# A change to a kernel

A Trainium2 kernel in Tile for eight cores. Each change is traced through the code before it is run; then its result is given, and at the end why.

## The inputs

From the reference program:

~~~python
kernel_name = 'mk_adaln_d1_jaxref_r8_43ea11'
~~~

The reference program's inputs, by name, type and shape, before any split over the cores:

~~~text
L0_attn_x: bfloat16 [4, 512, 256]
L0_attn_wq: bfloat16 [256, 256]
L0_attn_wk: bfloat16 [256, 64]
L0_attn_wv: bfloat16 [256, 64]
L0_attn_wo: bfloat16 [256, 256]
L0_ffn_gate_w: bfloat16 [16, 256]
L0_ffn_expert_up_w: bfloat16 [16, 352, 256]
L0_ffn_expert_down_w: bfloat16 [16, 256, 176]
L0_ffn_shared_up_w: bfloat16 [704, 256]
L0_ffn_shared_down_w: bfloat16 [256, 352]
L0_c: bfloat16 [4, 256]
L0_wmod: bfloat16 [256, 1536]
~~~

## The kernel

This version passes the check below.

~~~python
import contextlib
import math
import ml_dtypes
import numpy as np
import concourse.bass as bass
from concourse import mybir
from concourse.kernels.custom_comms.operand import get_peer_info
from concourse.libnrt import PhysicalAddress, logical_to_physical_core_id
ACT = mybir.ActivationFunctionType
ALU = mybir.AluOpType
AX = mybir.AxisListType
BF = mybir.dt.bfloat16
F32 = mybir.dt.float32
REPEAT = 2
GROUPS = [list(range(8))]
def input_shard_spec():
    return {
        "L0_attn_x": (("core_a", "core_b"), None, None),
        "L0_c": (("core_a", "core_b"), None),
    }
def _tables():
    f = np.arange(64)[None, :]
    p = np.arange(128)[:, None]
    masks = np.stack([2 * f + j >= p for j in range(2)]).astype(np.float32)
    ident = np.eye(128, dtype=np.float32)
    ones8 = np.zeros((128, 4, 32), np.float32)
    for i in range(4):
        ones8[:, i, 8 * i : 8 * i + 8] = 1
    key = np.arange(256)[None, :]
    caps = np.stack([np.where(key <= 2 * p + j, 3.3e38, -3.3e38) for j in range(2)]).astype(np.float32)
    b = ml_dtypes.bfloat16
    return masks.astype(b), ident.astype(b), ones8.reshape(128, 128).astype(b), caps.astype(b)
def kernel(tc, ins, outs):
    nc = tc.nc
    out = outs[0]
    x, c = ins["L0_attn_x"], ins["L0_c"]
    wq, wk, wv, wo = (ins["L0_attn_" + n] for n in ("wq", "wk", "wv", "wo"))
    gate_w, eu, ed = ins["L0_ffn_gate_w"], ins["L0_ffn_expert_up_w"], ins["L0_ffn_expert_down_w"]
    su, sd, wmod = ins["L0_ffn_shared_up_w"], ins["L0_ffn_shared_down_w"], ins["L0_wmod"]
    np_mask, np_id, np_ones8, np_cap = _tables()
    d_mask, d_id = nc.inline_tensor(np_mask, name="t_mask"), nc.inline_tensor(np_id, name="t_id")
    d_ones8 = nc.inline_tensor(np_ones8, name="t_ones")
    d_cap = nc.inline_tensor(np_cap, name="t_cap")
    with (
        tc.sbuf_pool(name="w", bufs=1) as w,
        tc.sbuf_pool(name="st", bufs=4) as st,
        tc.sbuf_pool(name="pp", bufs=8) as pp,
        tc.tile_pool(name="dp", bufs=1, space=bass.MemoryType.DRAM) as dp,
        tc.psum_pool(name="ps", bufs=3) as ps,
        tc.psum_pool(name="pm", bufs=2) as pm,
        contextlib.ExitStack() as es,
    ):
        ET = mybir.EngineType
        es.enter_context(tc.manual_schedule(engines={ET.PE, ET.Activation, ET.DVE, ET.Pool, ET.SP}))
        def S():
            return ps.tile([128, 2, 512], F32, name="s")
        def M(dt=F32):
            return pm.tile([128, 512 if dt == F32 else 1024], dt, name="m")
        xa = w.tile([128, 4, 256], BF, name="xa")
        xv = x[0].rearrange("(k p) d -> p k d", p=128)
        cT = w.tile([128, 2], BF, name="cT")
        wm = w.tile([128, 2, 1536], BF, name="wm")
        wmv = wmod[:, :].rearrange("(k p) n -> p k n", p=128)
        ident = w.tile([128, 128], BF, name="ident")
        ones8 = w.tile([128, 4, 32], BF, name="ones8")
        wqs = w.tile([128, 2, 288], BF, name="wqs")
        nc.vector.memzero(wqs[:, :, 256:288])
        wks = w.tile([128, 2, 64], BF, name="wks")
        wkp = w.tile([128, 2, 8, 32], BF, name="wkp")
        wvs = w.tile([128, 2, 64], BF, name="wvs")
        wos = w.tile([128, 2, 256], BF, name="wos")
        wog = w.tile([128, 2, 256], BF, name="wog")
        mask = w.tile([128, 64], BF, name="mask")
        cap = w.tile([128, 256], BF, name="cap")
        xo = w.tile([128, 2, 256], BF, name="xo")
        wdT = w.tile([128, 9, 256], BF, name="wdT")
        cwB = w.tile([128, 2, 22, 128], BF, name="cwB")
        edt = cwB[0:48].rearrange("p q c n -> p (q c n)")[:, 0:4096].unsqueeze(1)
        gwT = w.tile([128, 2, 16], BF, name="gwT")
        suT = w.tile([128, 2, 704], BF, name="suT")
        euT = w.tile([128, 2, 5632], BF, name="euT")
        edT = w.tile([128, 1, 4096], BF, name="edT")
        nc.sync.dma_start(out=xa[:, 0:2], in_=xv[:, 0:2])
        nc.scalar.dma_start(out=cT[:], in_=c[0].rearrange("(k p) -> p k", p=128))
        nc.gpsimd.dma_start(out=ident[:], in_=d_id[:, :])
        nc.gpsimd.dma_start(out=ones8[:].rearrange("p a b -> p (a b)"), in_=d_ones8[:, :])
        nc.sync.dma_start(out=xa[:, 2:4], in_=xv[:, 2:4])
        nc.scalar.dma_start(out=wm[:, :, 0:512], in_=wmv[:, :, 0:512])
        nc.sync.dma_start(out=wks[:], in_=wk[:, :].rearrange("(k p) n -> p k n", p=128))
        nc.sync.dma_start(out=wqs[:, :, 0:256], in_=wq[:, :].rearrange("(k p) n -> p k n", p=128))
        nc.sync.dma_start(out=wvs[:], in_=wv[:, :].rearrange("(k p) n -> p k n", p=128))
        j = nc.sync.partition_id() % 2
        nc.sync.dma_start(out=mask[:], in_=d_mask[bass.ds(j, 1)].squeeze(0))
        nc.sync.dma_start(out=xo[:], in_=x[0].rearrange("(t p two) d -> two p t d", two=2, p=128)[bass.ds(j, 1)].squeeze(0))
        nc.sync.dma_start(out=wm[:, :, 512:1536], in_=wmv[:, :, 512:1536])
        nc.sync.dma_start(out=wos[:], in_=wo[:, :].rearrange("(k p) n -> p k n", p=128))
        nc.sync.dma_start(out=cap[:], in_=d_cap[bass.ds(j, 1)].squeeze(0))
        nc.sync.dma_start_transpose(out=gwT[:], in_=gate_w[:, :])
        nc.sync.dma_start_transpose(out=suT[:], in_=su[:, :])
        nc.sync.dma_start_transpose(out=euT[:], in_=eu[:, :, :].flatten_outer_dims())
        nc.sync.dma_start_transpose(out=edT[:], in_=ed[:, :, :].flatten_outer_dims()[:, 0:128])
        nc.sync.dma_start_transpose(out=wdT[:, 6:8], in_=sd[:, 0:256])
        nc.sync.dma_start_transpose(out=wdT[0:96, 8:9], in_=sd[:, 256:352])
        nc.sync.dma_start_transpose(out=edt, in_=ed[:, :, :].flatten_outer_dims()[:, 128:176])
        tails = edt[:, 0].rearrange("p (h e d) -> p h e d", h=2, e=8)
        packed = wdT[:, 0:6].rearrange("p (h c) d -> p h c d", h=2)
        for e in range(8):
            r0 = e * 48
            while r0 < e * 48 + 48:
                r1 = min(e * 48 + 48, (r0 // 128 + 1) * 128)
                n = r1 - r0
                nc.sync.dma_start(
                    out=packed[r0 % 128 : r0 % 128 + n, :, r0 // 128], in_=tails[r0 - e * 48 : r1 - e * 48, :, e]
                )
                r0 = r1
        warm = w.tile([128, 512], BF, name="warm")
        nc.vector.memzero(warm[:])
        dum = w.tile([128, 2], F32, name="dum")
        nc.scalar.activation(dum[:], warm[:, 0:2], ACT.Exp)
        nc.vector.memzero(wkp[:])
        ebase = w.tile([128, 16], F32, name="ebase")
        mhalf = w.tile([128, 4], F32, name="mhalf")
        onec = w.tile([128, 1], BF, name="onec")
        nc.gpsimd.memset(onec[:], 1.0)
        gs = w.tile([128, 2, 8], F32, name="gs")
        cwb = w.tile([128, 2, 128], BF, name="cwb")
        nc.gpsimd.memset(mhalf[:], -0.5)
        nc.gpsimd.memset(ebase[:], math.e)
        nc.gpsimd.memset(gs[:], -1e30)
        nc.gpsimd.memset(cwb[:], 0.0)
        vpad = w.tile([128, 4, 8, 160], BF, name="vpad")
        nc.vector.memzero(vpad[:, 0:2].rearrange("p k g c -> p (k g c)").bitcast(F32))
        nc.gpsimd.memset(vpad[:, 2:4].rearrange("p k g c -> p (k g c)").bitcast(F32), 0.0)
        pw = M()
        def dummies(n):
            for _ in range(n):
                nc.tensor.matmul(pw[:], lhsT=warm[:, 0:128], rhs=warm[:], start=True, stop=True)
        dummies(11)
        jpe = nc.tensor.partition_id() % 2
        sc = w.tile([128, 2], F32, name="sc")
        nc.scalar.activation(sc[:], cT[:], ACT.Exp, scale=-1.0)
        scb = w.tile([128, 2, 128], BF, name="scb")
        scv = w.tile([128, 2], BF, name="scv")
        def silu_c():
            nc.vector.tensor_scalar_add(sc[:], sc[:], 1.0)
            yield
            nc.vector.reciprocal(sc[:], sc[:])
            yield
            nc.vector.tensor_mul(scv[:], sc[:], cT[:])
            yield
        mods = w.tile([128, 8], F32, name="mods")
        def mod_mm(m0):
            p = M()
            for a in range(2):
                for dc in range(2):
                    for k in range(2):
                        o = (m0 + a) * 256 + dc * 128
                        nc.tensor.matmul(
                            p[:, 2 * a + dc : 2 * a + dc + 1], lhsT=wm[:, k, o : o + 128], rhs=scv[:, k : k + 1],
                            start=(k == 0), stop=(k == 1),
                        )
            return p
        def mod_evac(dst, p):
            nc.vector.tensor_copy(dst[:, 0:2], p[:, 0:2])
            nc.vector.tensor_scalar_add(dst[:, 2:4], p[:, 2:4], 1.0)
        def ln_stats(src, n, more=lambda: None):
            stt = st.tile([128, n, 6], F32, name="lnst")
            agg = st.tile([128, n, 2], F32, name="lnag")
            for b in range(n):
                nc.vector.bn_stats(out=stt[:, b], in_=src[:, b])
            more()
            for b in range(n):
                nc.vector.bn_aggr(out=agg[:, b], in_=stt[:, b])
            more()
            rs = st.tile([128, n], F32, name="lnrs")
            nc.vector.tensor_scalar_add(rs[:], agg[:, :, 1], 1e-5)
            nc.gpsimd.tensor_tensor(rs[:], rs[:], mhalf[:, 0:n], op=ALU.pow)
            return agg, rs
        def ln_norm(dst, src, n, agg, rs):
            for b in range(n):
                nc.vector.tensor_scalar(
                    dst[:, b], src[:, b], agg[:, b, 0:1], rs[:, b : b + 1], op0=ALU.subtract, op1=ALU.mult
                )
        xn = w.tile([128, 4, 256], BF, name="xn")
        hT = w.tile([128, 2, 256, 2], BF, name="hT")
        hflat = hT[:].rearrange("p c f two -> p c (f two)")
        QT = w.tile([128, 2, 2, 4, 128], BF, name="QT")
        KT = w.tile([128, 2, 512], BF, name="KT")
        def h_transpose(hf):
            if hf == 0:
                pt = ps.tile([128, 2, 1024], BF, name="s")
            else:
                pt = M(BF)[:].rearrange("p (c n) -> p c n", c=2)
            for dc in range(2):
                for kb in range(2):
                    nc.tensor.transpose(
                        pt[:, dc, kb * 128 : (kb + 1) * 128],
                        xn[:, 2 * hf + kb, dc * 128 : (dc + 1) * 128], ident[:],
                    )
            return pt
        def h_evac(hf, pt, dc, eng):
            o, i = hflat[:, dc, hf * 256 : (hf + 1) * 256], pt[:, dc, 0:256]
            if eng == "v":
                nc.vector.tensor_scalar(o, i, mods[:, 2 + dc : 3 + dc], mods[:, dc : dc + 1], op0=ALU.mult, op1=ALU.add)
            else:
                nc.scalar.activation(o, i, ACT.Identity, scale=mods[:, 2 + dc : 3 + dc], bias=mods[:, dc : dc + 1])
        def qk_mm(hf, t):
            p = S()
            for k in range(2):
                nc.tensor.matmul(
                    p[0:128, 1, 0:256], lhsT=wkp[:, k, 4 * t : 4 * t + 4].rearrange("p g d -> p (g d)")[:, 0:128],
                    rhs=hflat[:, k, hf * 256 : (hf + 1) * 256], start=(k == 0), stop=(k == 1),
                )
            for i in range(4):
                o = t * 128 + i * 8
                for k in range(2):
                    nc.tensor.matmul(
                        p[0:128, 0, i * 128 : (i + 1) * 128], lhsT=wqs[:, k, o : o + 128],
                        rhs=hT[:, k, hf * 128 : (hf + 1) * 128, bass.ds(jpe, 1)].squeeze(2),
                        start=(k == 0), stop=(k == 1),
                    )
            return p
        def kB_mm():
            p = M()
            for t in range(2):
                for k in range(2):
                    nc.tensor.matmul(
                        p[0:128, t * 256 : (t + 1) * 256],
                        lhsT=wkp[:, k, 4 * t : 4 * t + 4].rearrange("p g d -> p (g d)")[:, 0:128],
                        rhs=hflat[:, k, 256:512], start=(k == 0), stop=(k == 1),
                    )
            return lambda: nc.vector.tensor_copy(KT[0:128, :, 256:512], p[0:128].rearrange("p (t n) -> p t n", t=2))
        def qB_mm(t):
            p = M()
            for i in range(4):
                o = t * 128 + i * 8
                for k in range(2):
                    nc.tensor.matmul(
                        p[0:128, i * 128 : (i + 1) * 128], lhsT=wqs[:, k, o : o + 128],
                        rhs=hT[:, k, 128:256, bass.ds(jpe, 1)].squeeze(2), start=(k == 0), stop=(k == 1),
                    )
            return lambda: nc.vector.tensor_copy(QT[0:128, 1, t].rearrange("p i q -> p (i q)"), p[0:128])
        def k_evac(hf, t, p):
            nc.vector.tensor_copy(KT[0:128, t, hf * 256 : (hf + 1) * 256], p[0:128, 1, 0:256])
        def q_evac(hf, t, p, eng):
            f = nc.vector.tensor_copy if eng == "v" else nc.scalar.copy
            f(QT[0:128, hf, t].rearrange("p i q -> p (i q)"), p[0:128, 0])
        def v_mm(hf):
            pv = M()
            for kb in range(2):
                for k in range(2):
                    nc.tensor.matmul(
                        pv[:, kb * 64 : (kb + 1) * 64],
                        lhsT=hflat[:, k, (2 * hf + kb) * 128 : (2 * hf + kb + 1) * 128], rhs=wvs[:, k],
                        start=(k == 0), stop=(k == 1),
                    )
            return pv
        def v_evac(hf, pv):
            vc = st.tile([128, 16, 8], BF, name="vc")
            nc.vector.tensor_copy(vc[:].rearrange("p a d -> p (a d)"), pv[:, 0:128])
            nc.gpsimd.tensor_copy(
                vpad[:, 2 * hf : 2 * hf + 2].rearrange("p k g (i c) -> p (k g) i c", c=40)[:, :, :, 0:8],
                vc[:].unsqueeze(2).broadcast_to((128, 16, 4, 8)),
            )
        scale = 1.0 / math.sqrt(8)
        yT = w.tile([128, 2, 2, 128], BF, name="yT")
        def scores(hf, t, kb, mid, pre):
            nq = 64 if kb == 2 * hf + 1 else 128
            ss = []
            for rp in range(2):
                s = S()
                ss.append(s)
            for _ in range(REPEAT if nq == 128 else 1):
                for r in range(4):
                    nc.tensor.matmul(
                        ss[r // 2][:, r % 2, 0 : 4 * nq], lhsT=KT[32 * r : 32 * r + 32, t, kb * 128 : (kb + 1) * 128],
                        rhs=QT[32 * r : 32 * r + 32, hf, t, :, 128 - nq : 128], start=True, stop=True,
                    )
            if pre is not None:
                pre()
            res = []
            for rp in range(2):
                P = pp.tile([128, 2, 512], BF, name="P")
                nc.scalar.activation(P[:, :, 0 : 4 * nq], ss[rp][:, :, 0 : 4 * nq], ACT.Exp, scale=scale)
                if kb >= 2 * hf:
                    pd = P[:, :, 0 : 4 * nq].rearrange("p c (h q) -> p c h q", q=nq)[:, :, :, 0:64]
                    nc.vector.tensor_tensor(
                        pd, pd, mask[:].unsqueeze(1).unsqueeze(1).broadcast_to((128, 2, 4, 64)), op=ALU.mult
                    )
                res.append(P)
                if rp == 0 and mid is not None:
                    mid()
            return res
        def pv(hf, t, kb, Ps, nd, first, last):
            nq = 64 if kb == 2 * hf + 1 else 128
            for i in range(4):
                for a in range(2):
                    for r in range(4):
                        lhsT = vpad[:, kb, 4 * t + r, 32 * i : 32 * i + 32] if a == 0 else ones8[:, i]
                        nc.tensor.matmul(
                            nd[32 * r : 32 * r + 32, a * 256 + 128 - nq : a * 256 + 128], lhsT=lhsT,
                            rhs=Ps[r // 2][:, r % 2, i * nq : (i + 1) * nq],
                            start=(first and i == 0 and a == 0), stop=(last and i == 3),
                            tile_position=(0, 32 * r), skip_group_check=True,
                        )
        stray = w.tile([128, 4, 128], BF, name="stray")
        safe = w.tile([1, 2], mybir.dt.int32, name="safe")
        def check_range(hf):
            pk = M()
            for t in range(2):
                nc.tensor.matmul(pk[0:1, 0:128], lhsT=onec[:], rhs=stray[:, 2 * hf + t], start=(t == 0), stop=(t == 1))
            cnt = st.tile([1, 1], F32, name="cnt")
            nc.vector.tensor_reduce(cnt[:], pk[0:1, 0:128], axis=AX.X, op=ALU.add)
            nc.vector.tensor_scalar(safe[:, hf : hf + 1], cnt[:], 0.0, None, op0=ALU.is_equal)
        def load_ok(hf):
            return nc.values_load(
                safe[:, hf : hf + 1], min_val=0, max_val=1,
                skip_runtime_bounds_check_because="a comparison result, 0 or 1",
            )
        yrow = w.tile([128, 2, 128], BF, name="yrow")
        def safe_attention(hf, ok, more=None):
            nk = 256 * (hf + 1)
            with tc.If(ok < 1, preferred_fallthrough_block=True):
                b0 = M()
                b1 = M() if hf else b0
                sc0 = b0[:, 0:nk]
                pt = b1[:, 256 : 256 + nk // 2].bitcast(BF)
                py = b1[:, 240:248] if hf else b0[:, 400:408]
                with tc.For_i(0, 4) as i:
                    qi = st.tile([128, 2, 128], BF, name="f_q")
                    nc.vector.tensor_copy(qi[:], QT[:, hf, :, bass.ds(i, 1)].squeeze(2))
                    for t in range(2):
                        for r in range(4):
                            nc.tensor.matmul(
                                sc0, lhsT=qi[32 * r : 32 * r + 32, t],
                                rhs=KT[32 * r : 32 * r + 32, t, 0:nk], start=True, stop=True,
                            )
                            sm = st.tile([128, 512], F32, name="f_s")
                            nc.vector.tensor_tensor(sm[:, nk - 256 : nk], sc0[:, nk - 256 : nk], cap[:], op=ALU.min)
                            if hf:
                                nc.vector.tensor_copy(sm[:, 0:256], sc0[:, 0:256])
                            mx = st.tile([128, 1], F32, name="f_m")
                            nc.vector.tensor_reduce(mx[:], sm[:, 0:nk], axis=AX.X, op=ALU.max)
                            nc.vector.tensor_scalar(sm[:, 0:nk], sm[:, 0:nk], mx[:], scale, op0=ALU.subtract, op1=ALU.mult)
                            pr = st.tile([128, 512], BF, name="f_p")
                            nc.gpsimd.tensor_tensor(
                                pr[:, 0:nk], ebase[:, 0:1].broadcast_to((128, nk)), sm[:, 0:nk], op=ALU.pow
                            )
                            dn = st.tile([128, 1], F32, name="f_d")
                            nc.vector.tensor_reduce(dn[:], pr[:, 0:nk], axis=AX.X, op=ALU.add)
                            nc.vector.reciprocal(dn[:], dn[:])
                            for kb in range(nk // 128):
                                nc.tensor.transpose(
                                    pt[:, kb * 128 : (kb + 1) * 128], pr[:, kb * 128 : (kb + 1) * 128], ident[:]
                                )
                            pT = st.tile([128, 512], BF, name="f_pt")
                            nc.vector.tensor_copy(pT[:, 0:nk], pt[:, 0:nk])
                            for kb in range(nk // 128):
                                nc.tensor.matmul(
                                    py, lhsT=pT[:, kb * 128 : (kb + 1) * 128], rhs=vpad[:, kb, 4 * t + r, 0:8],
                                    start=(kb == 0), stop=(kb == nk // 128 - 1),
                                )
                            nc.vector.tensor_scalar(
                                yrow[:, t, bass.ds(32 * r + 8 * i, 8)], py, dn[:], None, op0=ALU.mult
                            )
                for t in range(2):
                    nc.tensor.transpose(pt[:, t * 128 : (t + 1) * 128], yrow[:, t], ident[:])
                nc.vector.tensor_copy(yT[:, :, hf], pt[:, 0:256].rearrange("p (t n) -> p t n", t=2))
                if more is not None:
                    more()
        def normalize(hf, t, nd):
            rec = st.tile([128, 128], F32, name="rec")
            nc.vector.reciprocal(rec[:], nd[:, 256:384])
            nc.vector.tensor_mul(yT[:, t, hf], nd[:, 0:128], rec[:])
            clip = st.tile([128, 128], F32, name="clip")
            def in_range():
                eng = nc.vector if (hf, t) == (1, 1) else nc.gpsimd
                eng.tensor_scalar(clip[:], rec[:], 1e20, 1e-25, op0=ALU.min, op1=ALU.max)
                eng.tensor_tensor(stray[:, 2 * hf + t], clip[:], rec[:], op=ALU.subtract)
            state["chk"].append(in_range)
        steps = []
        for hf in range(2):
            for t in range(2):
                kbs = [0, 1] if hf == 0 else [2, 3, 0, 1]
                for n, kb in enumerate(kbs):
                    steps.append((hf, t, kb, n == 0, n == len(kbs) - 1))
        state = {"pend": [], "nd": None, "chk": []}
        def range_ops():
            while state["chk"]:
                state["chk"].pop(0)()
        def flush_pv(keep):
            while len(state["pend"]) > keep:
                hf, t, kb, first, last, Ps = state["pend"].pop(0)
                if first:
                    state["nd"] = M()
                pv(hf, t, kb, Ps, state["nd"], first, last)
                if last:
                    normalize(hf, t, state["nd"])
        def att_step(n, mid=None, pre=None, lag=2):
            hf, t, kb, first, last = steps[n]
            state["pend"].append((hf, t, kb, first, last, scores(hf, t, kb, mid, pre)))
            flush_pv(lag)
        mods2 = w.tile([128, 4], F32, name="mods2")
        grow = w.tile([128, 2, 256], F32, name="grow")
        gtl = w.tile([128, 2, 16, 48], BF, name="gtl")
        utl = w.tile([128, 2, 16, 48], BF, name="utl")
        sel = w.tile([128, 22 * 128], BF, name="sel")
        def prep_mods():
            mod_evac(mods2, mod_mm(3))
        def prep_row(a):
            m = (2, 5)[a]
            pg = M()
            for k in range(2):
                nc.tensor.matmul(
                    pg[:, 0:256], lhsT=scb[:, k], rhs=wm[:, k, m * 256 : (m + 1) * 256], start=(k == 0), stop=(k == 1)
                )
            g = st.tile([128, 256], F32, name="gfl")
            gsg = st.tile([128, 256], F32, name="gsg")
            gab = st.tile([128, 256], F32, name="gab")
            if a:
                nc.scalar.copy(g[:], pg[:, 0:256])
            else:
                nc.vector.tensor_copy(g[:], pg[:, 0:256])
            yield
            nc.vector.tensor_scalar(gsg[:], g[:], 0.0, 2.0, op0=ALU.is_ge, op1=ALU.mult)
            nc.vector.scalar_tensor_tensor(gab[:], g[:], -1.0, g[:], op0=ALU.mult, op1=ALU.max)
            nc.vector.tensor_scalar_max(gab[:], gab[:], 0.25)
            nc.vector.scalar_tensor_tensor(grow[:, a], gsg[:], 1.0, gab[:], op0=ALU.subtract, op1=ALU.mult)
        def prep_pool():
            nc.gpsimd.tensor_copy(
                sel[:, 0:2048].rearrange("p (e n) -> p e n", n=128), ident[:, 0:16].unsqueeze(2).broadcast_to((128, 16, 128))
            )
            nc.gpsimd.tensor_copy(
                sel[:, 2048:2816].rearrange("p (e n) -> p e n", n=48), ident[:, 0:16].unsqueeze(2).broadcast_to((128, 16, 48))
            )
        def prep_tails(k):
            euv = euT[:].rearrange("p k (e i) -> p k e i", e=16)
            nc.gpsimd.tensor_copy(gtl[:, k], euv[:, k, :, 128:176])
            nc.gpsimd.tensor_copy(utl[:, k], euv[:, k, :, 304:352])
        def prep_wo():
            nc.gpsimd.tensor_tensor(wog[:], wos[:], grow[:, 0].unsqueeze(1).broadcast_to((128, 2, 256)), op=ALU.mult)
        gtf, utf = gtl[:].rearrange("p k e i -> p k (e i)"), utl[:].rearrange("p k e i -> p k (e i)")
        x2 = w.tile([128, 2, 256], F32, name="x2")
        xn2 = w.tile([128, 2, 256], BF, name="xn2")
        h2T = w.tile([128, 2, 2, 128], BF, name="h2T")
        cwT = w.tile([128, 2, 128], BF, name="cwT")
        cwD = [dp.tile([16, 128], BF, name=f"cwD{q}") for q in range(2)]
        def spread_main(q):
            nc.sync.dma_start(out=cwD[q][:], in_=cwT[0:16, q])
            for a in (0, 8):
                nc.sync.dma_start(
                    out=cwB[:, q, a : a + 8].rearrange("p a b -> p (a b)"),
                    in_=cwD[q][a : a + 8].rearrange("a b -> (a b)").unsqueeze(0).broadcast_to((128, 1024)),
                )
        def post(q):
            po = M()
            for t in range(2):
                nc.tensor.matmul(po[:, 0:256], lhsT=yT[:, t, q], rhs=wog[:, t], start=(t == 0), stop=(t == 1))
            yield
            nc.vector.tensor_add(x2[:, q], po[:, 0:256], xo[:, q])
            yield
            yield
            stt = st.tile([128, 6], F32, name="lnst2")
            agg = st.tile([128, 2], F32, name="lnag2")
            rs = st.tile([128, 1], F32, name="lnrs2")
            nc.vector.bn_stats(out=stt[:], in_=x2[:, q])
            yield
            nc.vector.bn_aggr(out=agg[:], in_=stt[:])
            yield
            nc.vector.tensor_scalar_add(rs[:], agg[:, 1:2], 1e-5)
            nc.gpsimd.tensor_tensor(rs[:], rs[:], mhalf[:, 0:1], op=ALU.pow)
            yield
            nc.vector.tensor_scalar(xn2[:, q], x2[:, q], agg[:, 0:1], rs[:], op0=ALU.subtract, op1=ALU.mult)
            yield
            pt = M(BF)
            for dc in range(2):
                nc.tensor.transpose(pt[:, dc * 128 : (dc + 1) * 128], xn2[:, q, dc * 128 : (dc + 1) * 128], ident[:])
            yield
            for dc in range(2):
                nc.vector.tensor_scalar(
                    h2T[:, q, dc], pt[:, dc * 128 : (dc + 1) * 128], mods2[:, 2 + dc : 3 + dc], mods2[:, dc : dc + 1],
                    op0=ALU.mult, op1=ALU.add,
                )
            yield
        def gate_a(q):
            pl = M()
            for dc in range(2):
                nc.tensor.matmul(pl[:, 0:16], lhsT=h2T[:, q, dc], rhs=gwT[:, dc], start=(dc == 0), stop=(dc == 1))
            return pl
        def gate_x(q, pl):
            lg = pl[:, 0:16]
            mx = st.tile([128, 1], F32, name="mx")
            nc.vector.tensor_reduce(mx[:], lg, axis=AX.X, op=ALU.max)
            lm = st.tile([128, 16], F32, name="lm")
            nc.vector.tensor_scalar(lm[:], lg, mx[:], None, op0=ALU.subtract)
            ex = st.tile([128, 16], F32, name="ex")
            nc.gpsimd.tensor_tensor(ex[:], ebase[:], lm[:], op=ALU.pow)
            return lm, ex
        def gate_b(q, lm, ex):
            nc.vector.tensor_reduce(gs[:, q, 0:4], lm[:].rearrange("p (g e) -> p g e", g=4), axis=AX.X, op=ALU.max)
            yield
            m8 = st.tile([128, 8], F32, name="m8")
            gr = st.tile([128, 8], F32, name="gr")
            nc.vector.max(m8[:], gs[:, q])
            nc.vector.memset(m8[:, 2:8], 1.0)
            yield
            nc.vector.match_replace(gr[:], m8[:], gs[:, q], 2.0)
            yield
            nc.vector.tensor_scalar(gr[:, 0:4], gr[:, 0:4], 2.0, -1e30, op0=ALU.not_equal, op1=ALU.mult)
            yield
            msk = st.tile([128, 16], F32, name="msk")
            nc.vector.tensor_tensor(
                msk[:].rearrange("p (g e) -> p g e", g=4), gr[:, 0:4].unsqueeze(2).broadcast_to((128, 4, 4)),
                lm[:].rearrange("p (g e) -> p g e", g=4), op=ALU.add,
            )
            yield
            e8 = st.tile([128, 8], F32, name="e8")
            er = st.tile([128, 16], F32, name="er")
            nc.vector.max(e8[:], msk[:])
            nc.vector.memset(e8[:, 4:8], 1.0)
            yield
            nc.vector.match_replace(er[:], e8[:], msk[:], 2.0)
            yield
            sm = st.tile([128, 1], F32, name="sm")
            nc.vector.tensor_reduce(sm[:], ex[:], axis=AX.X, op=ALU.add)
            cw = st.tile([128, 16], F32, name="cw")
            ws = st.tile([128, 1], F32, name="ws")
            nc.vector.scalar_tensor_tensor(
                cw[:], er[:], 2.0, ex[:], op0=ALU.is_equal, op1=ALU.mult, accum_out=ws[:]
            )
            yield
            yield
            nc.vector.scalar_tensor_tensor(ws[:], sm[:], 1e-20, ws[:], op0=ALU.mult, op1=ALU.add)
            yield
            nc.vector.reciprocal(ws[:], ws[:])
            yield
            nc.vector.tensor_scalar(cwb[:, q, 0:16], cw[:], ws[:], None, op0=ALU.mult)
            yield
        def gate_c(q):
            pc = M(BF)
            nc.tensor.transpose(pc[:, 0:128], cwb[:, q], ident[:])
            return lambda: nc.vector.tensor_copy(cwT[:, q], pc[:, 0:128])
        def spread(q, c0, vec=False):
            n = min(8, 22 - c0)
            pb = S()
            for cc in range(n):
                o = (c0 + cc) * 128
                nc.tensor.matmul(
                    pb[:, cc // 4, (cc % 4) * 128 : (cc % 4 + 1) * 128], lhsT=sel[:, o : o + 128], rhs=cwT[:, q],
                    start=True, stop=True,
                )
            (nc.vector.tensor_copy if vec else nc.scalar.copy)(
                cwB[:, q, c0 : c0 + n].rearrange("p a b -> p (a b)"), pb[:].rearrange("p a b -> p (a b)")[:, 0 : n * 128]
            )
        shared = [(suT, cc * 128, suT, 352 + cc * 128, wdT[: 96 if cc == 2 else 128, 6 + cc], None) for cc in range(3)]
        main = [(euT, e * 352, euT, e * 352 + 176, edT[:, 0, e * 256 : (e + 1) * 256], e) for e in range(16)]
        tail = [(gtf, cc * 128, utf, cc * 128, wdT[:, cc], 16 + cc) for cc in range(6)]
        order = [shared[2]] + shared[0:2] + main + tail
        groups = [order[0:1]] + [order[a : a + 4] for a in range(1, 25, 4)]
        mine = w.tile([128, 2, 256], BF, name="mine")
        avs, late = {}, {}
        def up(q, n, via_act=False):
            g = groups[n]
            m = 96 if len(g) == 1 else 128
            gu = S()
            for b, ch in enumerate(g):
                for a in range(2):
                    for k in range(2):
                        src, o = ch[2 * a], ch[2 * a + 1]
                        po = a * 256 + (b % 2) * 128
                        nc.tensor.matmul(
                            gu[0:m, b // 2, po : po + 128], lhsT=src[:, k, o : o + m], rhs=h2T[:, q, k],
                            start=(k == 0), stop=(k == 1),
                        )
            sg = pp.tile([128, 4, 128], BF, name="sg")
            if (q, n) not in avs:
                avs[q, n] = pp.tile([128, 4, 128], BF, name="av", bufs=14)
            av = avs[q, n]
            nb = len(g)
            hb = (nb + 1) // 2
            wd = min(nb, 2) * 128
            sgv = sg[:].rearrange("p (h b) t -> p h (b t)", h=2)
            avv = av[:].rearrange("p (h b) t -> p h (b t)", h=2)
            nc.scalar.activation(sgv[0:m, 0:hb, 0:wd], gu[0:m, 0:hb, 0:wd], ACT.Silu)
            uv = gu[0:m, 0:hb, 256 : 256 + wd]
            if via_act:
                ub = pp.tile([128, 4, 128], BF, name="ub")
                uv = ub[:].rearrange("p (h b) t -> p h (b t)", h=2)[0:m, 0:hb, 0:wd]
                nc.scalar.copy(uv, gu[0:m, 0:hb, 256 : 256 + wd])
            late[q, n] = lambda: nc.vector.tensor_mul(avv[0:m, 0:hb, 0:wd], sgv[0:m, 0:hb, 0:wd], uv)
        def gated(q, n):
            late[q, n]()
        def weigh(q, n, eng):
            g, av = groups[n], avs[q, n]
            rt = [b for b in range(len(g)) if g[b][5] is not None]
            if rt:
                b0, c0 = rt[0], g[rt[0]][5]
                eng.tensor_tensor(
                    av[:, b0 : len(g)], av[:, b0 : len(g)], cwB[:, q, c0 : c0 + len(rt)], op=ALU.mult
                )
        accs = {}
        def down(q, n, stop=False, cols=slice(0, 256)):
            if q not in accs:
                accs[q] = M()
            g = groups[n]
            m = 96 if len(g) == 1 else 128
            for b, ch in enumerate(g):
                nc.tensor.matmul(
                    accs[q][:, cols], lhsT=avs[q, n][0:m, b], rhs=ch[4][0:m, cols],
                    start=(n == 0 and b == 0), stop=(stop and b == 3), skip_group_check=True,
                )
        def finish(q, cols=slice(0, 256)):
            yq = st.tile([128, 256], F32, name="yq")
            nc.vector.tensor_mul(yq[:, cols], accs[q][:, cols], grow[:, 1, cols])
            nc.vector.tensor_add(mine[:, q, cols], yq[:, cols], x2[:, q, cols])
        got = [w.tile([128, 8, 256], BF, name=f"got{q}") for q in range(2)]
        def collect(q):
            ov = out[:, :, :].rearrange("b (t p two) d -> t p b two d", two=2, t=2)[q]
            recv = cc.sems[q]
            for arm in tc.SwitchCoreId([mybir.EngineType.Pool], n=128):
                rank = arm.logical % 8
                cores = [
                    PhysicalAddress.from_phys(
                        logical_to_physical_core_id(arm.logical - rank + r, arm.node_id_4), node_id=arm.node_id_4
                    )
                    for r in range(8)
                ]
                if rank:
                    peer = get_peer_info(cores[rank], cores[0])
                    cc.remote_dma(
                        got[q][:, rank], mine[:, q], remote_sem=recv, pid=peer.peer_pid,
                        routing_id=peer.peer_routing_id, dma_engine_mask=peer.peer_dma_mask,
                    )
                else:
                    total = sum(get_peer_info(cores[r], cores[0]).peer_dma_mask.bit_count() for r in range(1, 8))
                    cc.wait_inc(recv, total, acquire=[got[q][:]])
            gv = got[q][:].rearrange("p (b two) d -> p b two d", two=2)
            nc.sync.dma_start(out=ov[:, 0, 0], in_=mine[:, q])
            nc.scalar.dma_start(out=ov[:, 0, 1], in_=gv[:, 0, 1])
            nc.sync.dma_start(out=ov[:, 1:4], in_=gv[:, 1:4])
        def nx(g, n):
            for _ in range(n):
                next(g, None)
        csil = silu_c()
        stA = ln_stats(xa[:, 0:2], 2, lambda: nx(csil, 1))
        nx(csil, 1)
        stB = ln_stats(xa[:, 2:4], 2)
        pmod = mod_mm(0)
        nc.gpsimd.tensor_copy(wkp[:, :, :, 0:8], wks[:].rearrange("p k (g d) -> p k g d", d=8))
        ln_norm(xn[:, 0:2], xa[:, 0:2], 2, *stA)
        mod_evac(mods, pmod)
        ptA = h_transpose(0)
        h_evac(0, ptA, 0, "v")
        h_evac(0, ptA, 1, "a")
        ln_norm(xn[:, 2:4], xa[:, 2:4], 2, *stB)
        pA0 = qk_mm(0, 0)
        k_evac(0, 0, pA0)
        q_evac(0, 0, pA0, "a")
        pvA = v_mm(0)
        pA1 = qk_mm(0, 1)
        v_evac(0, pvA)
        ptB = h_transpose(1)
        k_evac(0, 1, pA1)
        q_evac(0, 1, pA1, "v")
        h_evac(1, ptB, 0, "v")
        h_evac(1, ptB, 1, "v")
        nc.gpsimd.tensor_copy(scb[:], scv[:].unsqueeze(2).broadcast_to((128, 2, 128)))
        prep_pool()
        evs = []
        att_step(0, lambda: kB_mm()())
        ev = qB_mm(0)
        att_step(1)
        ev()
        pvB = v_mm(1)
        v_evac(1, pvB)
        att_step(2)
        att_step(3)
        att_step(4)
        att_step(5, lambda: qB_mm(1)(), lag=3)
        r0 = prep_row(0)
        att_step(6, pre=lambda: nx(r0, 2))
        prep_wo()
        att_step(7, pre=prep_mods)
        range_ops()
        att_step(8, pre=lambda: check_range(0))
        ok0 = load_ok(0)
        safe_attention(0, ok0)
        prep_tails(0)
        r1 = prep_row(1)
        p0 = post(0)
        att_step(9, pre=lambda: nx(p0, 5))
        nx(p0, 1)
        prep_tails(1)
        att_step(10, lag=3)
        nx(p0, 1)
        range_ops()
        for q in range(2):
            nc.gpsimd.memset(got[q][:].rearrange("p r d -> p (r d)").bitcast(F32), 0.0)
        att_step(11, pre=lambda: nx(p0, 1), lag=4)
        nx(p0, 1)
        nc.scalar.activation(dum[:], warm[:, 0:2], ACT.Silu)
        flush_pv(1)
        gp, dv = nc.gpsimd, nc.vector
        p1 = post(1)
        up(0, 0)
        flush_pv(0)
        s0 = gate_x(0, gate_a(0))
        g0 = gate_b(0, *s0)
        nx(g0, 1)
        gated(0, 0)
        up(0, 1, via_act=True)
        nx(p1, 1)
        nx(g0, 1)
        nx(p1, 2)
        range_ops()
        gated(0, 1)
        up(0, 2, via_act=True)
        nx(p1, 1)
        nx(g0, 1)
        nx(p1, 1)
        nx(g0, 1)
        nx(p1, 1)
        nx(g0, 1)
        up(0, 3, via_act=True)
        check_range(1)
        gated(0, 2)
        nx(p1, 1)
        nx(g0, 4)
        up(0, 4, via_act=True)
        up(0, 5, via_act=True)
        nx(p1, 2)
        up(0, 6, via_act=True)
        ok1 = load_ok(1)
        safe_attention(1, ok1, lambda: nx(post(1), 20))
        pl = gate_a(1)
        nx(g0, 3)
        up(1, 0, via_act=True)
        gc = gate_c(0)
        s1 = gate_x(1, pl)
        gated(0, 3)
        gc()
        spread_main(0)
        gated(0, 4)
        g1 = gate_b(1, *s1)
        nx(g1, 2)
        up(1, 1, via_act=True)
        nx(g1, 1)
        gated(0, 5)
        nx(r1, 1)
        nx(g1, 2)
        gated(0, 6)
        cc = es.enter_context(
            tc.collective(replica_groups=GROUPS, shared_outs=[got[0][:], got[1][:]], sems=2)
        )
        cc.wait_entry_barrier(synchronizes=[got[0][:], got[1][:]])
        nx(g1, 1)
        gated(1, 0)
        up(1, 2, via_act=True)
        gated(1, 1)
        nx(g1, 20)
        up(1, 3)
        gated(1, 2)
        weigh(0, 2, gp)
        weigh(0, 3, gp)
        weigh(0, 4, gp)
        down(0, 0)
        spread(0, 16)
        gated(1, 3)
        weigh(0, 1, dv)
        up(1, 4)
        gc = gate_c(1)
        gc()
        spread_main(1)
        weigh(0, 5, dv)
        nx(r1, 1)
        gated(1, 4)
        up(1, 5)
        down(0, 1)
        down(0, 2)
        gated(1, 5)
        up(1, 6)
        weigh(0, 6, gp)
        down(0, 3)
        spread(1, 16)
        down(0, 5)
        gated(1, 6)
        weigh(1, 6, dv)
        down(0, 4)
        down(0, 6, stop=True)
        weigh(1, 5, dv)
        weigh(1, 1, dv)
        weigh(1, 2, dv)
        weigh(1, 4, gp)
        finish(0)
        collect(0)
        weigh(1, 3, dv)
        for n in (0, 6, 5, 1, 2):
            down(1, n)
        for cols in (slice(0, 128), slice(128, 256)):
            down(1, 3, cols=cols)
            down(1, 4, stop=True, cols=cols)
            finish(1, cols)
        collect(1)
        es.close()
~~~

## The check

Each version is built for the chip and then run in the instruction-level simulator with its race detector on. The run must end, and the outputs must be finite and agree with the reference within bounds. A version can fail by a data race, a semaphore race, a deadlock, NaN or inf, wrong values, a read of memory that it has not written, or a refusal by the build. The simulator fills memory that was never written with NaN and refuses most reads of bytes that still belong to an earlier tile. Tile gives a tile its slot at its first write; tiles of one tag take their slots in the order in which the code first writes them, while other ready work may be reordered; a deadlock over slots is found when the kernel is built. The race detector takes semaphore waits and drains, with what follows from them, as order. Queue order serves between TensorE's matmuls and transposes, except in the row-tile case below; on another engine it does not order a compute instruction's write after an earlier compute instruction's read, whatever the distance. It also counts as data races, when nothing orders them, two engines on one PSUM bank and 32-partition quadrant, reads included; two matmuls from different row tiles of one tiling mode into one bank and quadrant; and two Pool instructions in which different Q7 cores both read or both write the same 16 partitions, the cores being counted from each operand's start partition. A wait on an engine's compute instruction covers its earlier compute instructions. Most reads of SBUF or PSUM bytes last written under another tensor's name are refused, padding included.

## Change 1, to the kernel above

~~~diff
--- before.py
+++ after.py
@@ -75,7 +75,7 @@
         xo = w.tile([128, 2, 256], BF, name="xo")
         wdT = w.tile([128, 9, 256], BF, name="wdT")
         cwB = w.tile([128, 2, 22, 128], BF, name="cwB")
-        edt = cwB[0:48].rearrange("p q c n -> p (q c n)")[:, 0:4096].unsqueeze(1)
+        edt = cwB[:].rearrange("p q c n -> p (q c n)")[:, 0:4352].unsqueeze(1)
         gwT = w.tile([128, 2, 16], BF, name="gwT")
         suT = w.tile([128, 2, 704], BF, name="suT")
         euT = w.tile([128, 2, 5632], BF, name="euT")
@@ -100,9 +100,10 @@
         nc.sync.dma_start_transpose(out=euT[:], in_=eu[:, :, :].flatten_outer_dims())
         nc.sync.dma_start_transpose(out=edT[:], in_=ed[:, :, :].flatten_outer_dims()[:, 0:128])
         nc.sync.dma_start_transpose(out=wdT[:, 6:8], in_=sd[:, 0:256])
-        nc.sync.dma_start_transpose(out=wdT[0:96, 8:9], in_=sd[:, 256:352])
-        nc.sync.dma_start_transpose(out=edt, in_=ed[:, :, :].flatten_outer_dims()[:, 128:176])
-        tails = edt[:, 0].rearrange("p (h e d) -> p h e d", h=2, e=8)
+        nc.sync.dma_start_transpose(out=edt[:, :, 4096:4352], in_=sd[:, 224:352])
+        nc.sync.dma_start_transpose(out=edt[:, :, 0:4096], in_=ed[:, :, :].flatten_outer_dims()[:, 48:176])
+        nc.sync.dma_start(out=wdT[0:96, 8], in_=edt[32:128, 0, 4096:4352])
+        tails = edt[80:128, 0, 0:4096].rearrange("p (h e d) -> p h e d", h=2, e=8)
         packed = wdT[:, 0:6].rearrange("p (h c) d -> p h c d", h=2)
         for e in range(8):
             r0 = e * 48
@@ -418,14 +419,13 @@
             gsg = st.tile([128, 256], F32, name="gsg")
             gab = st.tile([128, 256], F32, name="gab")
             if a:
-                nc.scalar.copy(g[:], pg[:, 0:256])
+                nc.scalar.activation(g[:], pg[:, 0:256], ACT.Copy, scale=2.0)
             else:
-                nc.vector.tensor_copy(g[:], pg[:, 0:256])
-            yield
-            nc.vector.tensor_scalar(gsg[:], g[:], 0.0, 2.0, op0=ALU.is_ge, op1=ALU.mult)
+                nc.vector.tensor_scalar_mul(g[:], pg[:, 0:256], 2.0)
+            yield
+            nc.vector.tensor_scalar(gsg[:], g[:], 0.0, 0.5, op0=ALU.is_ge, op1=ALU.subtract)
             nc.vector.scalar_tensor_tensor(gab[:], g[:], -1.0, g[:], op0=ALU.mult, op1=ALU.max)
-            nc.vector.tensor_scalar_max(gab[:], gab[:], 0.25)
-            nc.vector.scalar_tensor_tensor(grow[:, a], gsg[:], 1.0, gab[:], op0=ALU.subtract, op1=ALU.mult)
+            nc.vector.scalar_tensor_tensor(grow[:, a], gab[:], 0.5, gsg[:], op0=ALU.max, op1=ALU.mult)
         def prep_pool():
             nc.gpsimd.tensor_copy(
                 sel[:, 0:2048].rearrange("p (e n) -> p e n", n=128), ident[:, 0:16].unsqueeze(2).broadcast_to((128, 16, 128))
@@ -677,19 +677,20 @@
         att_step(3)
         att_step(4)
         att_step(5, lambda: qB_mm(1)(), lag=3)
+        att_step(6)
         r0 = prep_row(0)
-        att_step(6, pre=lambda: nx(r0, 2))
+        att_step(7, pre=prep_mods)
+        nx(r0, 2)
+        range_ops()
         prep_wo()
-        att_step(7, pre=prep_mods)
-        range_ops()
         att_step(8, pre=lambda: check_range(0))
         ok0 = load_ok(0)
         safe_attention(0, ok0)
         prep_tails(0)
         r1 = prep_row(1)
         p0 = post(0)
-        att_step(9, pre=lambda: nx(p0, 5))
-        nx(p0, 1)
+        att_step(9, pre=lambda: nx(p0, 1), lag=3)
+        nx(p0, 5)
         prep_tails(1)
         att_step(10, lag=3)
         nx(p0, 1)
~~~

### Trace

1. The diff, in order.
   - `edt` becomes a view of all 128 partitions of `cwB`, 4352 columns wide. It was 48 partitions and 4096 columns.
   - The `sd[:, 256:352]` transpose into `wdT[0:96, 8:9]` becomes a 128-column transpose of `sd[:, 224:352]` into `edt[:, :, 4096:4352]`. The `ed` tail transpose takes columns 48:176. A plain SP DMA fills `wdT[0:96, 8]`, and `tails` starts at partition 80.
   - `prep_row` doubles `g`, makes `gsg` with `is_ge, subtract 0.5`, and folds the max into the last instruction.
   - `att_step(6)` loses its `pre`. Row 0 runs after `att_step(7, pre=prep_mods)`, and `range_ops` moves ahead of `prep_wo`. Tag `m` of pool `pm` (2 slots) is involved.
   - `att_step(9)` takes `nx(p0, 1)` and `lag=3`, followed by `nx(p0, 5)`. Tags `m` and `P` are involved.

2. Extents of the staging. `cwB` is `[128, 2, 22, 128]`, so a partition holds 5632 elements, and 4352 fit. `ed` flattens to 4096 rows. `[:, 48:176]` gives 128 columns, hence an output of `[128, 1, 4096]`, the form `edT` already receives. `sd[:, 224:352]` gives 256 rows by 128 columns, hence `[128, 1, 256]`. Column 4096 lies 8192 bytes into the row, a multiple of 32. The Trainium skill's DMA page asks for an SBUF destination, a 2-byte dtype, a partition count that is a multiple of 16 and 32-byte SBUF alignment. Destination, dtype, 128 partitions and the in-row offset meet this, and both DMAs are on SP. The page states no alignment for the DRAM source, whose offsets are now 96 and 448 bytes.

3. Does each partition carry the intended weight row? For `sd`, partition p holds column 224 + p, so p = 32 is column 256 and p = 127 is column 351. `wdT[0:96, 8]` from `edt[32:128, 0, 4096:4352]` therefore gets 256..351 in `[96, 256]` on both sides. For `ed`, partition p holds column 48 + p, so 80 is column 128 and 127 is column 175. `tails` has 48 partitions, and `h=2, e=8, d=256` multiplies to 4096. First trip e = 0: `tails[0:48, :, 0]` goes to partitions 0..47, chunk 0. At e = 2, r0 = 96 is split into `[0:32]` to partitions 96..127 of chunk 0 and `[32:48]` to partitions 0..15 of chunk 1. At e = 7, r0 = 336 gives r1 = 384, n = 48, partitions 80..127 of chunk 2. All are right.

4. Who writes these bytes before the reads, and who overwrites them? Both transposes write `cwB` under its own name before the copies. Tile tracks the read-after-write and makes SP wait for completion, which the DMA page requires since one queue does not order dependent DMAs. Columns 4096:4352 and 0:4096 do not overlap. Later writers of `cwB` are `spread_main` and `spread`. `spread_main(1)` covers elements 2816..4863 and so crosses the `sd` staging at 4096..4351. The plain copy out of it is an earlier traced reader of the same tile, so Tile adds the write-after-read wait. `weigh` reads only chunks that `spread_main` (0..15) and `spread(q, 16)` (16..21) have rewritten. `down` reads the shared partial chunk as `wdT[:96, 8]`, exactly the 96 partitions copied.

5. `prep_row` arithmetic. Let v be the PSUM value. `g` = 2v, exact. `gsg` = (g >= 0) − 0.5 = ±0.5. `gab` = max(−2v, 2v) = 2|v|. `grow` = max(2|v|, 0.5)·(±0.5) = ±max(|v|, 0.25). The old form was (2·[v>=0] − 1)·max(|v|, 0.25), the same number, with v = 0 giving +0.25 in both. Could `ACT.Copy` with `scale=2.0` drop the scale? The ScalarE page gives ACTIVATE as `func(scale * in + bias)` and lists multiplying by a constant among its work. An immediate scale and a PSUM input are allowed. The DVE multiply has one PSUM input, and the last instruction reads two SBUF tiles starting at partition 0. `g`, `gsg` and `gab` are all written before they are read.

6. Generator counts. `prep_row` still has one yield, so `nx(r0, 2)` runs it all and leaves `grow[:, 0]` written before `prep_wo`. `r1` still gets two calls: copy first, then the vector part, before `finish(0)`. `wog` is written before `post(0)` issues its matmuls.

7. Do the two `m` slots hold through steps 5 to 8? After step 5 (lag 3) pending is {3, 4, 5} and nd(0,1) is live; the `qB_mm(1)` tile is evacuated at once. Step 6 appends, then flushes 3, where `normalize(0, 1)` ends nd(0,1), and flushes 4, which opens nd(1,0). Step 7: `prep_mods` takes the other slot and `mod_evac` frees it; `pv` 5 follows. Then `pg` takes that slot and `tensor_scalar_mul` frees it. Step 8: `pk` takes it and `tensor_reduce` frees it, then `pv` 6 runs, leaving {7, 8}. `safe_attention(0)` needs only `b0`, beside nd(1,0). There are never three live tiles.

8. Does `range_ops` still cover `stray` before `check_range(0)`? `chk` holds (0,0) from step 3's flush and (0,1) from step 6's. Both run after step 7, writing `stray[:, 0]` and `stray[:, 1]`. Running them on Pool ahead of `prep_wo` changes order only; their operands start at partition 0, so each Q7 core keeps its own 16 partitions.

9. The larger lag at step 9 could exhaust slots: does it? Step 9 makes pending {7, 8, 9} and flushes nothing. nd(1,0) stays live, and `po` takes the second `m` slot during `pre`. `nx(p0, 5)` then runs the add into `x2`, which frees `po`, the empty yield, `bn_stats`, `bn_aggr` and `rs`. The total is six calls, as before. Step 10's scores write two P tiles beside the six of {7, 8, 9}: eight, and the tag has `bufs=8`. Slots come from `pv` 6, which precedes them in PE order, so no cycle arises. `lag=3` then flushes 7, whose `last` runs `normalize(1, 0)` and frees nd(1,0). Step 11 again holds eight P tiles with {8, 9, 10, 11}, and the BF16 `pt` of `post(0)` finds an `m` slot.

10. Late consumers. `normalize(1, 0)` now falls in step 10, still ahead of the `range_ops` before step 11, so `stray[:, 2]` is written before `check_range(1)`. `stray[:, 3]` comes from the later `range_ops`. Pending before `flush_pv(1)` is {8, 9, 10, 11}, as in the old order. The `ps` tag sees the same two score tiles per step, freed by the Exp reads. Separate live PSUM tiles lie in separate banks, so moving `po` or `pg` adds no bank shared between engines.

11. Weighing. No data, slot or operand fault remains. The riskiest new access is the `sd` staging inside `cwB` that `spread_main(1)` overwrites; the traced read `in_=edt[32:128, 0, 4096:4352]` makes that write wait. The eight-slot P peak at step 10 fits exactly. A small doubt remains over the 128-column transposes starting at columns 48 and 224, for which no source alignment rule is stated. The forecast is a pass.

Verdict before the run: it passes the check (chance of passing: 89 in 100).

### Result

The version passed the check.

## Why change 1 passed

A near version deadlocked:

~~~text
concourse.bass_interp.DeadlockException: Deadlock detected!
Tile m_633 (needed by I-634, InstMatmult from kernel.py::159) is waiting for a slot of tag 'm' (without tag= or offset=, a tile's tag is its name) of pool 'pm' (bufs=2); all of that tag's slots are held by m_585, m_618.
If the tiles on a line above must be live at the same time, raise bufs= for their tag or give some of them another tag.
Core 0, ins I-635, InstMatmult from kernel.py::159 deadlocked waiting for instruction I-634, InstMatmult from kernel.py::159 to start in instruction I-635
[cut]
~~~

From that version to this one:

~~~diff
--- before.py
+++ after.py
@@ -416,14 +416,15 @@
                     pg[:, 0:256], lhsT=scb[:, k], rhs=wm[:, k, m * 256 : (m + 1) * 256], start=(k == 0), stop=(k == 1)
                 )
-            g = pg[:, 0:256]
-            if a:
-                g = st.tile([128, 256], F32, name="gfl")[:]
-                nc.scalar.copy(g, pg[:, 0:256])
+            g = st.tile([128, 256], F32, name="gfl")
             gsg = st.tile([128, 256], F32, name="gsg")
             gab = st.tile([128, 256], F32, name="gab")
-            yield
-            nc.vector.tensor_scalar(gsg[:], g, 0.0, 2.0, op0=ALU.is_ge, op1=ALU.mult)
-            nc.vector.tensor_scalar(gab[:], g, 0.25, None, op0=ALU.abs_max)
-            nc.vector.scalar_tensor_tensor(grow[:, a], gsg[:], 1.0, gab[:], op0=ALU.subtract, op1=ALU.mult)
+            if a:
+                nc.scalar.activation(g[:], pg[:, 0:256], ACT.Copy, scale=2.0)
+            else:
+                nc.vector.tensor_scalar_mul(g[:], pg[:, 0:256], 2.0)
+            yield
+            nc.vector.tensor_scalar(gsg[:], g[:], 0.0, 0.5, op0=ALU.is_ge, op1=ALU.subtract)
+            nc.vector.scalar_tensor_tensor(gab[:], g[:], -1.0, g[:], op0=ALU.mult, op1=ALU.max)
+            nc.vector.scalar_tensor_tensor(grow[:, a], gab[:], 0.5, gsg[:], op0=ALU.max, op1=ALU.mult)
         def prep_pool():
             nc.gpsimd.tensor_copy(
@@ -679,7 +680,6 @@
         att_step(6)
         r0 = prep_row(0)
-        nx(r0, 1)
         att_step(7, pre=prep_mods)
-        nx(r0, 1)
+        nx(r0, 2)
         range_ops()
         prep_wo()
~~~

The easiest place to break is tag `m`, with `bufs=2`. After `att_step(6)` flushes steps 3 and 4, nd(1,0) holds one slot until `normalize(1, 0)` has read it, in step 10, so `prep_mods` has only the other slot.

Change 1 calls `nx(r0, 2)` after `att_step(7, pre=prep_mods)`. `mod_evac` has then released the `mod_mm` tile before `pg` is first written, and `nc.vector.tensor_scalar_mul(g[:], pg[:, 0:256], 2.0)` is `pg`'s only reader.

The near version ran `nx(r0, 1)` before `att_step(7, pre=prep_mods)`, with `g = pg[:, 0:256]`. Its readers came in the second `nx(r0, 1)`, after step 7, so `pg` stayed live. The message shows m_633 waiting while m_585 and m_618 hold both slots. Line 159 is the `nc.tensor.matmul(` of `mod_mm`, so m_633 is its tile. The only other tiles of the tag live in that stretch are nd(1,0) and `pg`, so these are m_585 and m_618.

The account of Tile under the check has a slot go to the first write in code order, and the message shows both slots still held: a slot returns only after its tile's last use, which for `pg` is its last reader. Either edit, the copy before the `yield` or the later call, would free the slot by this count; neither was run alone. In the starting kernel the copy before the `yield` and the whole `nx(r0, 2)` inside step 6's `pre` protected it.

The trace in hindsight. The forecast was right. Step 7 decided it: it counts nd(1,0), then the `prep_mods` tile, then `pg`, and finds "never three live tiles". The near version broke exactly that count.

Recounting bears out the partition map of step 3, the sign and clamp algebra of step 5, and step 9's six `post` calls and eight P tiles. 

Step 2 left open the transposes' source offsets of 96 and 448 bytes. The pass shows that the build and the simulator accept them with right values. It settles nothing about the chip, where they were not run.

To carry over. When a two-stage generator that holds a PSUM tile is moved around other code using the same two-slot tag, count the live tiles at each `yield`. Where the other slot is held, check that the tile's last reader is issued before the next tile of that tag is first written.
